# A change to a kernel

A Trainium2 kernel in raw Bass. Each change is traced through the code before it is run; then its result is given, and at the end why.

## The inputs

From the reference program:

~~~python
kernel_name = 'mk_dlrm_tower_d1_rec_r8_147a77'
~~~

The reference program's inputs, by name, type and shape:

~~~text
dense_ctx: float32 [512, 16]
ids: int32 [512, 16]
tbl_0: float32 [1250, 256]
tbl_1: float32 [1250, 256]
tbl_2: float32 [12500, 256]
tbl_3: float32 [1000, 256]
tbl_4: float32 [12500, 256]
tbl_5: float32 [1250, 256]
tbl_6: float32 [12500, 256]
tbl_7: float32 [1000, 256]
tbl_8: float32 [1250, 256]
tbl_9: float32 [1250, 256]
tbl_10: float32 [1250, 256]
tbl_11: float32 [12500, 256]
tbl_12: float32 [12500, 256]
tbl_13: float32 [1250, 256]
tbl_14: float32 [12500, 256]
tbl_15: float32 [12500, 256]
W_top1: float32 [64, 512]
b_top1: float32 [512]
W_top2: float32 [512, 256]
b_top2: float32 [256]
W_top3: float32 [256, 1]
L0_rec_Ws: float32 [3, 16, 256]
L0_rec_bs: float32 [3, 16]
~~~

## The kernel

This version passes the check below. Parts that the changes do not touch are left out, as marked.

~~~python
from contextlib import ExitStack
import numpy as np
import concourse.bass as bass
from concourse import mybir
F32 = mybir.dt.float32
I32 = mybir.dt.int32
ACT = mybir.ActivationFunctionType
AX = mybir.AxisListType
ALU = mybir.AluOpType
B, F, E = 512, 16, 256
P = 128
GB = P // F
NT = 4
UB = NT * GB
NU = B // UB
NV = 2
# ... lines 17 to 19 left out
NQ = 2
HB = UB // NQ
HC = P
CB = 2
SB = NQ * CB
NJ = 4
TR = P // NJ
PAIRS = F * (F - 1) // 2
COLS = PAIRS + F
YC = CB * COLS
NS = NU + 1
H1, H2 = 512, 256
HC1, HC2 = H1 // P, H2 // P
ROWS = 96
KROWS = ROWS + F + 1
VOCAB = [1250, 1250, 12500, 1000, 12500, 1250, 12500, 1000, 1250, 1250, 1250, 12500, 12500, 1250,
# ... lines 36 to 42 stand in the diff
DVE_SUMS = [(NU - 2, 0), (NU - 1, 1), (NU, 1)]
ACT_SUMS = STAGES[:STAGES.index((NU - 4, 0))] + [
# ... lines 45 to 61 stand in the diff
            return ctx.enter_context(nc.sbuf_tensor(name, shape, dt))
        def pb(name, shape):
            return ctx.enter_context(nc.psum_tensor(name, shape, F32))
        def sem(name):
            return ctx.enter_context(nc.semaphore(name))
        ids_sb = sb("ids_sb", [P, B // GB], I32)
        vocab_sb = sb("vocab_sb", [P, 3])
        idf = sb("idf", [P, B // GB])
        idw = sb("idw", [P, B // GB])
        idx = sb("idx", [P, B // GB], I32)
        X = sb("X", [P, NV, NT, E])
        XT = sb("XT", [P, NV, NQ, NC, HC])
        PR = sb("PR", [P, 2, NQ, NC, GB, COLS])
# ... lines 75 to 87 stand in the diff
        b0row_sb = sb("b0row_sb", [1, TR])
        minus_half = sb("minus_half", [1, CB * F])
        bias_sb = sb("bias_sb", [P, 3])
        floor_sb = sb("floor_sb", [P, 3])
        lifted_sb = sb("lifted_sb", [P, 3])
        bias2 = sb("bias2", [P, 1])
        w1_sb = sb("w1_sb", [KROWS, H1])
        w2_sb = sb("w2_sb", [P, HC1, H2])
# ... lines 96 to 103 stand in the diff
        YD = pb("YD", [P, 512])
        ZB = pb("ZB", [P, 512])
        zb = ZB[:, 0:2 * SB * F].rearrange("q (b g) -> q b g", g=F)
        mask_g_ps = ZB[:, P:P + F]
        ids_in = sem("ids_in")
        vocab_in = sem("vocab_in")
# ... lines 110 to 113 left out
        weights_in = sem("weights_in")
        dense_in = sem("dense_in")
# ... lines 116 to 119 left out
        minus_half_ready = sem("minus_half_ready")
        gathered = [[sem(f"gathered{v}{q}") for q in range(NQ)] for v in range(NV)]
# ... lines 122 to 126 left out
        u_ready = sem("u_ready")
        u_read = sem("u_read")
        y_ready = sem("y_ready")
        z0_ready = sem("z0_ready")
        mask_ready = sem("mask_ready")
        zx_ready = sem("zx_ready")
        zb_ready = sem("zb_ready")
        prod_ready = sem("prod_ready")
        act_summed = sem("act_summed")
        dve_summed = sem("dve_summed")
        pool_step = sem("pool_step")
# ... lines 138 to 144 stand in the diff
        output = sem("output")
# ... lines 146 to 153 stand in the diff
            if not isinstance(value, int) or value > 0:
                eng.wait_ge(s, value)
        def halves_filled(n):
            return NQ * (n + 1)
        def dve_done(n, h=NQ - 1):
            if isinstance(n, int) and n <= 0:
# ... lines 160 to 166 stand in the diff
            return STAGES.index(half) + 1 + (STAGES.index(half) > STAGES.index((NU - 1, 0))) + part
        def piece(s, part=None):
            return NU - 1 + PIECES.index((s, part)) if isinstance(s, int) and s >= NU - 2 else s + 1
        def piece_blocks(s, part=None):
            return PIECE_BLOCKS[PIECES.index((s, part))] if s >= NU - 2 else stage_blocks(s)
        def wait_sums(eng, half):
            if half in ACT_SUMS:
                eng.wait_ge(act_summed, ACT_SUMS.index(half) + 1)
            if half in DVE_SUMS:
                eng.wait_ge(dve_summed, DVE_SUMS.index(half) + 1)
            if half in FOLDS:
                eng.wait_ge(fold_summed, FOLDS.index(half) + 1)
# ... lines 179 to 192 stand in the diff
            if isinstance(s, int) and s >= NU - 2 and part != 1:
                return T_bank[0][0][:, 0:P].rearrange("q (b g) -> q b g", g=F)
            return zb
        def u_psum(n, l):
# ... lines 197 to 225 stand in the diff
            sp.dma_start(ids_sb[:], ids).then_inc(ids_in, 16)
            sp.dma_start(ident_sb[:], ident).then_inc(ident_in, 16)
            sp.dma_start(bias_sb[:], bias).then_inc(bias_in, 16)
            for tile, src in ((w1l_sb, w1l), (w2l_sb, w2l), (w0_sb, w0), (mask_g_sb, mask_g),
                              (b0row_sb, b0row)):
                sp.dma_start(tile[:], src).then_inc(consts_in, 16)
# ... lines 232 to 249 stand in the diff
            pr = pr[:, :, first:first + F // 2 * h].rearrange("q n (k f g) -> q n k f g", f=h, g=h)
            if (f0, f1) == (0, h):
                pr = pr.rearrange("q n k f g -> q n k (f g)")
            else:
                pr = pr[:, :, 0, f0:f1, :]
# ... lines 255 to 257 left out
            return eng.tensor_tensor(pr, x0.broadcast_to(shape), x1.broadcast_to(shape), ALU.mult)
        def views(n, qs):
            if len(qs) == NQ:
                return (PR[:, n % 2, :, :, :, :].rearrange("q h c b s -> q (h c b) s"),
                        T[:, n % 2, :, :, :].rearrange("q h c n -> q (h c n)"),
                        XT[:, n % NV, :, :, :].rearrange("q h c n -> q (h c n)"))
            h = qs[0]
            return (PR[:, n % 2, h, :, :, :].rearrange("q c b s -> q (c b) s"),
                    T[:, n % 2, h, :, :].rearrange("q c n -> q (c n)"),
                    XT[:, n % NV, h, :, :].rearrange("q c n -> q (c n)"))
        @block.gpsimd
        def _(pool):
            def gather(n):
                wait(pool, transposed, halves_filled(n - NV))
                for g in range(NT):
                    pool.indirect_dma_start(
                        out=X[:, n % NV, g, :], out_offset=None, in_=table,
                        in_offset=bass.IndirectOffsetOnAxis(
                            ap=idx[:, NT * n + g:NT * n + g + 1], axis=0),
                    ).then_inc(gathered[n % NV][g // 2], 16)
# ... lines 278 to 286 stand in the diff
                    pr, _, x = views(n, qs)
                    multiply(nc.gpsimd, pr, x, x, (8, 0, pool_rows(n))).then_inc(pool_products, 1)
                if n < NU - 2:
                    gather(n + 2)
            pool.wait_ge(bias_in, 16)
            step = 0
            for s, l in FOLDS:
                b0 = act_share((s, l))
                q = prod[:, s % NPR, SB * l + b0:SB * (l + 1), :, :].rearrange("q b f g -> q b (f g)")
                if (s, l) == FOLDS[0]:
                    pool.wait_ge(prod_ready, outer_done((s, l)))
                    pool.tensor_scalar(q, q, bias_sb[:, l + 1:l + 2], 0.0, ALU.add, ALU.max)\
                        .then_inc(pool_step, 1)
                    step += 1
                    pool.wait_ge(pool_step, step)
                else:
                    pool.wait_ge(relu_ready, FOLDS.index((s, l)))
                pool.tensor_tensor(q[:, :, 0:P], q[:, :, 0:P], q[:, :, P:2 * P], ALU.add)\
                    .then_inc(pool_step, 1)
                step += 1
                pool.wait_ge(pool_step, step)
                pool.tensor_tensor(q[:, :, 0:P // 2], q[:, :, 0:P // 2], q[:, :, P // 2:P], ALU.add)\
                    .then_inc(folded, 1)
        @block.scalar
        def _(act):
            def fill(n, qs=(0, 1)):
                act.wait_ge(transposed, NQ * n + qs[-1] + 1)
                wait(act, dve_products, dve_done(n - NV))
                wait(act, pool_products, pool_done(n - NV))
                wait(act, u_ready, n - NV + 1)
                _, t, x = views(n, qs)
                act.activation(x, t, ACT.Copy).then_inc(xt_ready, len(qs))
            def square(n):
                wait(act, y_ready, 2 * (n - 1))
                act.wait_ge(xt_ready, halves_filled(n))
                pr, _, x = views(n, (0, 1))
                act.activation(pr[:, :, PAIRS:COLS], x.rearrange("q (n f) -> q n f", f=F), ACT.Square,
                               scale=ROOT_HALF).then_inc(squared, 1)
            def read_u(n, ls=(0, 1)):
                at = n * P
                if n == NU - 1:
                    l = ls[0]
                    act.wait_ge(u_ready, NU + l)
                    at += 3 * SB * F * l
                    act.activation(U[:, at:at + SB * F], u_psum(n, l), ACT.Copy).then_inc(u_read, 1)
                    return
                act.wait_ge(u_ready, n + 1 + (n == NU - 2))
                act.activation(U[:, at:at + 3 * P].rearrange("q (k w) -> q k w", k=2)[:, :, 0:SB * F],
                               YD[:, 0:P].rearrange("q (k w) -> q k w", k=2), ACT.Copy)\
                    .then_inc(u_read, 1)
            def sum_y(n, h):
                act.wait_ge(y_ready, 2 * n + h + 1)
                for b in range(CB):
                    y = Y[:, h, b * COLS:(b + 1) * COLS]
                    k = CB * h + b
                    last = act.activation(y, y, ACT.Relu, bias=bias2[:], scale=2.0,
                                          accum_out=zz[:, n, k:k + 1])
                last.then_inc(z0_ready, 1)
            def sum_prod(half, part=None):
# ... lines 346 to 348 left out
                for b in part or mine:
                    if half == (NU - 1, 0) and b == CB:
                        act.wait_ge(prod_ready, outer_done(half, 1))
                    q = prod[:, s % NPR, SB * l + b, :, :]
                    last = act.activation(q, q, ACT.Relu, bias=bias_sb[:, l + 1:l + 2],
                                          accum_out=sum_to(half)[:, b:b + 1])
                if b == mine[-1]:
                    last.then_inc(act_summed, 1)
            def relu_prod(half):
                s, l = half
# ... lines 359 to 394 stand in the diff
            act.wait_ge(bias_in, 16)
# ... lines 396 to 423 stand in the diff
            sum_y(NU - 2, 1)
            sum_prod((NU - 3, 0), [1, 2, 3])
            sum_prod((NU - 4, 1), [2])
            sum_y(NU - 1, 0)
            sum_prod((NU - 2, 0))
            sum_prod((NU - 4, 1), [3])
            sum_y(NU - 1, 1)
# ... lines 431 to 451 stand in the diff
            def link(ins):
                chain[0] += 1
                ins.then_inc(dve_step, 1)
                dve.wait_ge(dve_step, chain[0])
            dve.wait_ge(ids_in, 16)
            dve.wait_ge(vocab_in, 16)
            for cols in (slice(0, NT), slice(NT, B // GB)):
                link(dve.tensor_scalar(idw[:, cols], ids_sb[:, cols], 0.0, vocab_sb[:, 0:1], ALU.is_lt,
                                       ALU.mult))
                link(dve.scalar_tensor_tensor(out=idf[:, cols], in0=idw[:, cols],
                                              scalar=vocab_sb[:, 1:2], in1=ids_sb[:, cols],
                                              op0=ALU.add, op1=ALU.add))
# ... lines 464 to 469 stand in the diff
                .then_inc(bias2_ready, 1)
            dve.tensor_scalar(floor_sb[:], bias_sb[:], -1.0, None, ALU.mult).then_inc(floors_ready, 1)
            dve.tensor_scalar(lifted_sb[:], bias_sb[:], float(F * F), None, ALU.mult)\
                .then_inc(floors_ready, 1)
            dve.wait_ge(floors_ready, 2)
            def spread_z(s, part=None):
                b0, b1 = piece_blocks(s, part)
                if s < NU and b0 < SB:
                    dve.wait_ge(z0_ready, 2 * s + (1 if b1 == CB else 2))
                if s >= 1 and b1 > SB:
                    wait_sums(dve, (s - 1, 0))
                wait(dve, zb_ready, s if part is None and s < NU else
                     max(piece(*p) for p, (c0, c1) in zip([(NU - 3, None)] + PIECES, [(0, 2 * SB)] + PIECE_BLOCKS)
                         if c0 < b1 and b0 < c1 and piece(*p) < piece(s, part)))
                nb = b1 - b0
                dve.tensor_tensor(
                    zx[:, b0:b1, :],
                    zz[:, s, b0:b1].rearrange("q (b x) -> q b x", x=1).broadcast_to([P, nb, F]),
                    (mask_g_sb[:] if (s, part) == (NU - 1, 0) else mask_g_ps).rearrange("q (x g) -> q x g", x=1).broadcast_to([P, nb, F]),
                    ALU.mult).then_inc(zx_ready, 1)
            def outer(s, ls, part=None):
# ... lines 491 to 493 left out
                dve.wait_ge(zb_ready, piece(s, part))
                dve.wait_ge(u_read, min(s + 1, NU + (s == NU)))
                b0, b1 = SB * ls[0], SB * (ls[-1] + 1)
                if s == NU - 1 and ls == [0]:
                    b0, b1 = CB * part, CB * (part + 1)
                nb = b1 - b0
                dve.tensor_tensor(
                    prod[:, s % NPR, b0:b1, :, :],
                    stage_u(s)[:, b0:b1, :].rearrange("q b (f x) -> q b f x", x=1)
                    .broadcast_to([P, nb, F, F]),
                    zb_of(s, part)[:, b0:b1, :].rearrange("q b (x g) -> q b x g", x=1)
                    .broadcast_to([P, nb, F, F]), ALU.mult).then_inc(prod_ready, len(ls))
            def sum_prod(half):
                s, l = half
                dve.wait_ge(prod_ready, outer_done(half))
                for b in range(act_share(half), SB):
                    q = prod[:, s % NPR, SB * l + b, :, :].rearrange("q f g -> q (f g)")
                    last = dve.tensor_scalar(q, q, floor_sb[:, l + 1:l + 2], lifted_sb[:, l + 1:l + 2],
                                             ALU.max, ALU.add, accum_out=sum_to(half)[:, b:b + 1])
                last.then_inc(dve_summed, 1)
            def sum_fold(half):
# ... lines 515 to 517 left out
                q = prod[:, s % NPR, SB * l + b0:SB * (l + 1), :, :].rearrange("q b f g -> q b (f g)")
                dve.tensor_reduce(sum_to(half)[:, b0:SB], q[:, :, 0:P // 2], axis=AX.X, op=ALU.add)\
# ... lines 520 to 523 left out
            for n in range(NU):
                wait(dve, y_ready, 2 * (n - 1))
                left = [(8, pool_rows(n), 8)] if pool_rows(n) < 8 else []
                if n == 0:
                    for q in range(NQ):
                        dve.wait_ge(xt_ready, q + 1)
                        for rect in [(4, 0, 4)] + left + [(2, 0, 2), (1, 0, 1)]:
                            last = products(n, [q], rect)
                        last.then_inc(dve_products, 1)
                elif n < NU - 1:
# ... lines 534 to 565 left out
            outer(NU - 1, [0], 1)
            outer(NU - 1, [1], 1)
            sum_fold((NU - 3, 1))
            spread_z(NU)
            sum_prod((NU - 1, 1))
# ... lines 571 to 584 stand in the diff
                wait(pe, xt_ready, halves_filled(n - 2))
                wait(pe, dve_products, dve_done(n - 2))
                for h in hs:
                    pe.wait_ge(gathered[v][h], 32 * r + 32)
                    for c in range(NC):
                        last = pe.transpose(
                            T[:, v, h, c, :],
                            X[:, v, 2 * h:2 * h + 2, :].rearrange("q g (e c) -> q c (g e)", c=NC)
                            [:, c, :], ident_sb[:])
                    last.then_inc(transposed, 1)
            def layer_u(n, v, ls=(0, 1)):
                pe.wait_ge(xt_ready, halves_filled(n))
                if len(ls) == 2:
                    wait(pe, u_read, n)
                for l in ls:
                    for c in range(NC):
                        for j in range(NJ):
                            last = pe.matmul(
                                u_psum(n, l)[TR * j:TR * j + TR, :], (w1l_sb, w2l_sb)[l][:, c, :],
                                XT[:, v, :, c, CB * F * j:CB * F * (j + 1)],
                                start=c == 0, stop=c == NC - 1)
                last.then_inc(u_ready, 1)
            def contract(n, v, h, spreads=()):
                pe.wait_ge(dve_products, dve_done(n, h))
                wait(pe, pool_products, pool_done(n, h))
                pe.wait_ge(squared, n + 1)
                wait(pe, z0_ready, 2 * (n - 1) + h + 1)
                for c in range(NC):
                    if c >= NC - len(spreads):
                        spread_rows(*spreads[c - NC])
                    for j in range(NJ):
                        pe.matmul(
                            Y[TR * j:TR * j + TR, h, 0:YC], w0_sb[:, c, :],
                            PR[:, v, h, c, CB * j:CB * (j + 1), :].rearrange("q b s -> q (b s)"),
                            start=c == 0, stop=False)
                for j in range(NJ):
                    out_d = Y[TR * j:TR * j + TR, h, 0:YC].rearrange("q (b s) -> q b s", b=CB)
                    last = pe.matmul(out_d[:, :, PAIRS:COLS], b0row_sb[:],
                                     minus_half[:].rearrange("q (b f) -> q b f", b=CB),
                                     start=False, stop=True)
                last.then_inc(y_ready, 1)
            def spread_rows(s, part=None):
                b0, b1 = piece_blocks(s, part) if isinstance(s, int) else (0, 2 * SB)
                pe.wait_ge(zx_ready, piece(s, part))
                if not isinstance(s, int):
                    pe.wait_ge(prod_ready, 2 * s - 1)
                elif s == NU:
                    pe.wait_ge(prod_ready, outer_done((NU - 1, 0), 0))
                elif s == NU - 1:
                    pe.wait_ge(prod_ready, outer_done((s - 1, part)))
                elif s >= 1 and part != 0:
# ... lines 636 to 706 stand in the diff
            pe.wait_ge(minus_half_ready, 1)
            pe.matmul(mask_g_ps, ident_sb[:], mask_g_sb[:], start=True, stop=True).then_inc(mask_ready, 1)
            transpose(1, 1, 0, (0,))
            keep_busy(ZB[:, 2 * P:3 * P], 4)
            contract(0, 0, 0)
            transpose(1, 1, 0, (1,))
            layer_u(0, 0)
            contract(0, 0, 1)
            transpose(2, 0, 1)
# ... lines 716 to 734 stand in the diff
            spread_rows(NU - 3)
            contract(NU - 2, 1 - last, 1)
            contract(NU - 1, last, 0, [(NU - 2, 0)])
# ... lines 738 to 785 stand in the diff
    p = np.arange(P)
    first = np.concatenate([[0], np.cumsum(VOCAB)[:-1]])
    vocab = np.stack([np.tile(v, GB) for v in (np.array(VOCAB), first, first + np.array(VOCAB) - 1)],
                     axis=1).astype(f32)
    def stationary(l):
        w = np.zeros((2, EH, NC, 2, F), f32)
        for h in range(2):
# ... lines 793 to 799 stand in the diff
    for l in range(3):
# ... lines 801 to 809 stand in the diff
        "sel": sel,
        "w0": stationary(0), "w1l": stationary(1), "w2l": stationary(2),
        "b0row": np.tile(bs[0], 2)[None, :],
        "bias": np.stack([np.tile(b, P // F) for b in bs], axis=1),
        "w1": w1,
# ... lines 815 to 820 stand in the diff
    import concourse.bacc as bacc
    from concourse.bass_utils import run_bass_kernel_spmd
    nc = bacc.Bacc("TRN2", target_bir_lowering=False, num_devices=1)
    arrays, args = {}, {}
    for name, v in layout(inputs).items():
        v = np.ascontiguousarray(v)
# ... lines 827 to 829 left out
    out = nc.dram_tensor("out_0", (1, B), F32, kind="ExternalOutput").ap()
    build(nc, out=out, **args)
    r = run_bass_kernel_spmd(nc, [arrays], core_ids=[0])
    return r.results[0]["out_0"].reshape(B, 1)
~~~

## The check

Each version is built for the chip and then run in the instruction-level simulator with its race detector on. The run must end, and the outputs must be finite and agree with the reference within bounds. A version can fail by a data race, a semaphore race, a deadlock, NaN or inf, wrong values, a read of memory that it has not written, or a refusal by the build. The simulator fills memory that was never written with NaN and refuses most reads of bytes that still belong to an earlier tile.

## Change 1, to the kernel above

~~~diff
--- before.py
+++ after.py
@@ -36,7 +36,8 @@
          12500, 12500]
 FIRST_PAIR = {8: 0, 4: 64, 2: 96, 1: 112}
 ROOT_HALF = float(np.sqrt(np.float32(0.5)))
-POOL_ROWS = {0: 0, NU - 1: 8}
+POOL_FIRST = 2
+POOL_ROWS = {8: 5, 9: 5, 10: 5, 11: 5, 12: 5, 13: 5, NU - 1: 8}
 STAGES = [(s, l) for s in range(NU + 1) for l in range(2) if 0 <= s - l < NU]
 ACT_SHARE = {(NU - 2, 0): 2, (NU - 1, 1): 2, (NU, 1): 2, (NU - 3, 1): 0, (NU - 2, 1): 0}
 FOLDS = [(NU - 3, 1), (NU - 2, 1)]
@@ -45,17 +46,20 @@
     (NU - 4, 0), (NU - 3, 0), (NU - 2, 0), (NU - 4, 1), (NU - 1, 0), (NU - 1, 1), (NU, 1)]
 PIECES = [(NU - 2, 0), (NU - 2, 1), (NU - 1, 0), (NU - 1, 1), (NU, None)]
 PIECE_BLOCKS = [(0, SB), (SB, 2 * SB), (0, CB), (CB, 2 * SB), (SB, 2 * SB)]
-CHUNKS = [(0, 2), (2, 4), (4, 6), (6, 8), (8, 10), (10, 12), (12, 16)]
-LAST = len(CHUNKS) - 1
-FIRST = 5
-PW = 2 * UB
-LOOP = range(FIRST + 2, NU - 1)
+PC = 4
+NK = NU // PC
+PW = PC * UB
+LAST = NK - 1
+FLOW = 2
+FIRST = 7
+LOOP = range(3, FIRST)
+TOWER_LOOP = range(FIRST, NU - 1)
 def pool_rows(n):
-    return POOL_ROWS.get(n, 4)
+    return POOL_ROWS.get(n, 4) if n >= POOL_FIRST else 0
 def act_share(half):
     return ACT_SHARE.get(half, SB)
 def build(nc, table, ids, vocab, ident, mask_g, spread, sel, w0, w1l, w2l, b0row, bias,
-          w1, w2, b2, w3, dense, out):
+          w1, w2, b2, w3, b2row, w3row, dense, out):
     ctx = ExitStack()
     with ctx:
         def sb(name, shape, dt=F32):
@@ -75,13 +79,12 @@
         U = sb("U", [P, (NS + 2) * 2 * SB * F])
         zz = sb("zz", [P, NS + 1, 2 * SB])
         z2 = sb("z2", [P, NU, SB])
-        pair = sb("pair", [P, 3, 2, SB])
         zx = sb("zx", [P, 2 * SB, F])
         prod = sb("prod", [P, NPR, 2 * SB, F, F])
         ident_sb = sb("ident_sb", [P, P])
         mask_g_sb = sb("mask_g_sb", [P, F])
         spread_sb = sb("spread_sb", [P, P])
-        sel_sb = sb("sel_sb", [P, 2 * NJ, TR])
+        sel_sb = sb("sel_sb", [P, P // F, TR])
         w0_sb = sb("w0_sb", [P, NC, TR])
         w1l_sb = sb("w1l_sb", [P, NC, TR])
         w2l_sb = sb("w2l_sb", [P, NC, TR])
@@ -96,8 +99,13 @@
         b2_sb = sb("b2_sb", [P, HC2])
         w3_sb = sb("w3_sb", [P, HC2])
         H = sb("H", [KROWS, B])
-        h1 = sb("h1", [P, 3, HC1, P])
-        h2 = sb("h2", [P, 3, HC2, P])
+        h1 = sb("h1", [P, 2, HC1, PW])
+        h2 = sb("h2", [P, HC2, PW])
+        b2row_sb = sb("b2row_sb", [1, H2])
+        ones = sb("ones", [1, PW])
+        w3row_sb = sb("w3row_sb", [P, H2])
+        weighted = sb("weighted", [P, H2])
+        y_last = sb("y_last", [PW, 1])
         y_sb = sb("y_sb", [1, B])
         T = pb("T", [P, 2, NQ, NC, HC])
         Y = pb("Y", [P, 2, 512])
@@ -138,7 +146,8 @@
         relu_ready = sem("relu_ready")
         folded = sem("folded")
         fold_summed = sem("fold_summed")
-        paired = sem("paired")
+        zeroed = sem("zeroed")
+        h_in = sem("h_in")
         selected = sem("selected")
         hidden1 = sem("hidden1")
         hidden2 = sem("hidden2")
@@ -146,8 +155,8 @@
         h_ready = sem("h_ready")
         h1_ready = sem("h1_ready")
         h1_dve = sem("h1_dve")
+        last_done = sem("last_done")
         h2_ready = sem("h2_ready")
-        h2_dve = sem("h2_dve")
         y_done = sem("y_done")
         stored = sem("stored")
         def wait(eng, s, value):
@@ -160,7 +169,7 @@
                 return 1 + h if n == 0 else 0
             return NU + 1 + h if isinstance(n, int) and n == NU - 1 else n + 2
         def pool_done(n, h=NQ - 1):
-            return NU - 1 + h if isinstance(n, int) and n == NU - 1 else n
+            return n + 1 - POOL_FIRST + (h if isinstance(n, int) and n == NU - 1 else 0)
         def stage_blocks(s):
             return (SB if s == NU else 0), (SB if s == 0 else 2 * SB)
         def outer_done(half, part=0):
@@ -179,14 +188,11 @@
         def sum_to(half):
             s, l = half
             return zz[:, s + 1, SB:2 * SB] if l == 0 else z2[:, s - 1, :]
-        def sums_of(n0, n1):
+        def sums_of(k):
+            n0, n1 = PC * k, PC * (k + 1)
             return zz[:, n0:n1, 0:SB], zz[:, n0 + 1:n1 + 1, SB:2 * SB], z2[:, n0:n1, :]
         def stage_u(s):
             return U[:, s * P:(s + 1) * P].rearrange("q (b f) -> q b f", f=F)
-        def samples(k):
-            return slice(CHUNKS[k][0] * UB, CHUNKS[k][1] * UB)
-        def width(k):
-            return (CHUNKS[k][1] - CHUNKS[k][0]) * UB
         T_bank = [[T[:, p, q, :, :].rearrange("q c n -> q (c n)") for q in range(NQ)]
                   for p in range(2)]
         def zb_of(s, part=None):
@@ -197,29 +203,20 @@
             if isinstance(n, int) and n == NU - 1:
                 return T_bank[0][1][:, 0:SB * F] if l else YD[:, 4 * P - SB * F:4 * P]
             return YD[:, SB * F * l:SB * F * (l + 1)]
-        def in_flow(k):
-            return k < LAST - 1
-        def selected_psum(k):
-            return YD[0:ROWS, P:P + width(k)]
-        def hidden1_psum(k):
-            w = width(k)
-            banks = [YD[:, P:]] if in_flow(k) else [T_bank[1][0]] if k < LAST else [Y[:, 0, :], Y[:, 1, :]]
-            return [b[:, 0:HC1 // len(banks) * w].rearrange("q (c n) -> q c n", n=w) for b in banks]
+        def hidden1_psum(k, half):
+            bank = (YD[:, P:], YD[:, P:]) if k < FLOW else (YD[:, P:], T_bank[1][1]) if k < LAST else \
+                (Y[:, 1, :], YD[:, P:])
+            return bank[half][:, 0:2 * PW].rearrange("q (c n) -> q c n", n=PW)
         def hidden2_psum(k, c):
-            w = width(k)
-            if in_flow(k):
-                return YD[:, P + w * (c + 1):P + w * (c + 2)]
-            return T_bank[1][c][:, 0:w] if k == LAST else T_bank[0][1][:, w * (c + 1):w * (c + 2)]
+            return YD[:, P + PW * c:P + PW * (c + 1)] if k < FLOW else T_bank[1][0][:, PW * c:PW * (c + 1)]
         def output_psum(k):
-            w = width(k)
-            if k < LAST - 2:
-                return YD[0:1, 3 * P:3 * P + w]
-            at = 2 * P + PW * (k - LAST + 2)
-            return T_bank[0][1][0:1, at:at + w]
+            return YD[0:1, 3 * P:4 * P] if k < FLOW else T_bank[0][1][0:1, 2 * P:3 * P]
+        selected_psum = Y[2 * TR:3 * TR, 0, 0:PW]
+        last_psum = T_bank[1][1][:, 2 * PW:2 * PW + H2]
         def h1_of(k, c):
-            return h1[:, 0 if in_flow(k) else k - LAST + 2, c, 0:width(k)]
-        def h2_of(k, c):
-            return h2[:, 0 if in_flow(k) else k - LAST + 2, c, 0:width(k)]
+            return h1[:, 1 if k == LAST else 0, c, :]
+        def columns(k):
+            return slice(PW * k, PW * (k + 1)) if isinstance(k, int) else bass.ds(PW * k, PW)
         block = ctx.enter_context(nc.Block())
         @block.sync
         def _(sp):
@@ -232,18 +229,31 @@
             sp.wait_ge(xt_ready, 1)
             sp.dma_start(spread_sb[:], spread).then_inc(spread_in, 16)
             sp.wait_ge(xt_ready, 2 * NQ)
-            for tile, src in ((sel_sb, sel), (w1_sb, w1), (w2_sb, w2), (b2_sb, b2), (w3_sb, w3)):
+            for tile, src in ((sel_sb, sel), (w1_sb, w1), (w2_sb, w2), (b2_sb, b2), (w3_sb, w3),
+                              (b2row_sb, b2row), (w3row_sb, w3row)):
                 sp.dma_start(tile[:], src).then_inc(weights_in, 16)
             sp.dma_start(H[ROWS:KROWS, :], dense).then_inc(dense_in, 16)
-            for k in range(LAST - 1):
-                sp.wait_ge(z0_ready, 2 * CHUNKS[k][1])
-                wait_sums(sp, (CHUNKS[k][1], 1))
-                wait(sp, selected, k)
-                for l, src in enumerate(sums_of(*CHUNKS[k])):
-                    sp.dma_start(pair[:, l, :, :], src).then_inc(paired, 16)
-            sp.wait_ge(y_done, len(CHUNKS))
-            sp.dma_start(out, y_sb[:]).then_inc(stored, 16)
-            sp.wait_ge(stored, 16)
+            sp.wait_ge(zeroed, 1)
+            def to_rows(k, l):
+                src = sums_of(k)[l]
+                for g in range(P // F):
+                    sp.dma_start(H[TR * l:TR * l + F, PW * k + SB * PC * g:PW * k + SB * PC * (g + 1)]
+                                 .rearrange("q (n b) -> q n b", b=SB), src[F * g:F * (g + 1), :, :])\
+                        .then_inc(h_in, 16)
+            for k in range(LAST):
+                wait_sums(sp, (PC * (k + 1), 1))
+                sp.wait_ge(z0_ready, 2 * PC * (k + 1))
+                for l in range(3):
+                    to_rows(k, l)
+            sp.wait_ge(z0_ready, 2 * NU)
+            to_rows(LAST, 0)
+            wait_sums(sp, (NU - 1, 0))
+            to_rows(LAST, 1)
+            sp.wait_ge(y_done, LAST)
+            sp.dma_start(out[:, 0:PW * LAST], y_sb[:, 0:PW * LAST]).then_inc(stored, 16)
+            sp.wait_ge(last_done, 1)
+            sp.dma_start(out[:, PW * LAST:B].rearrange("x (n y) -> (x n) y", y=1), y_last[:]).then_inc(stored, 16)
+            sp.wait_ge(stored, 32)
         def multiply(eng, pr, x0, x1, rect):
             h, f0, f1 = rect
             first = FIRST_PAIR[h]
@@ -278,9 +288,9 @@
             pool.wait_ge(index_ready, 1)
             gather(0)
             pool.wait_ge(index_ready, 2)
-            gather(1)
-            gather(2)
-            for n in range(1, NU):
+            for n in range(1, POOL_FIRST + 2):
+                gather(n)
+            for n in range(POOL_FIRST, NU):
                 wait(pool, y_ready, 2 * (n - 1))
                 for qs in ([[0], [1]] if n == NU - 1 else [[0, 1]]):
                     pool.wait_ge(xt_ready, NQ * n + qs[-1] + 1)
@@ -359,36 +369,26 @@
                 act.wait_ge(prod_ready, outer_done(half))
                 q = prod[:, s % NPR, SB * l + act_share(half):SB * (l + 1), :, :]
                 act.activation(q, q, ACT.Relu, bias=bias_sb[:, l + 1:l + 2]).then_inc(relu_ready, 1)
-            def read_selected(k):
-                act.wait_ge(selected, k + 1)
-                act.activation(H[0:ROWS, samples(k)], selected_psum(k), ACT.Copy).then_inc(h_ready, 1)
-            def read_hidden1(k, c=None):
-                act.wait_ge(hidden1, HC1 * k + HC1 // len(hidden1_psum(k)))
-                p, to = hidden1_psum(k)[0], h1[:, 0 if in_flow(k) else k - LAST + 2, :, 0:width(k)]
-                if c is not None:
-                    p, to = p[:, c, :], to[:, c, :]
-                act.activation(to, p, ACT.Relu).then_inc(h1_ready, 1)
+            def read_hidden1(k, half):
+                act.wait_ge(hidden1, 2 * k + half + 1)
+                act.activation(h1[:, 1 if k == LAST else 0, 2 * half:2 * half + 2, :], hidden1_psum(k, half),
+                               ACT.Relu).then_inc(h1_ready, 1)
             def read_hidden2(k, c):
-                act.wait_ge(hidden2, HC2 * k + (c + 1 if k == LAST else HC2))
-                act.activation(h2_of(k, c), hidden2_psum(k, c), ACT.Relu, bias=b2_sb[:, c:c + 1])\
+                act.wait_ge(hidden2, 2 * k + c + 1)
+                act.activation(h2[:, c, :], hidden2_psum(k, c), ACT.Relu, bias=b2_sb[:, c:c + 1])\
                     .then_inc(h2_ready, 1)
             def read_output(k):
                 act.wait_ge(output, k + 1)
-                act.activation(y_sb[:, samples(k)], output_psum(k), ACT.Copy).then_inc(y_done, 1)
-            def read_tower(n):
-                k = (n - FIRST) // 2
-                if (n - FIRST) % 2 == 0:
-                    if 0 <= k - 1:
-                        for c in range(HC2):
-                            read_hidden2(k - 1, c)
-                    if 0 <= k and in_flow(k):
-                        read_selected(k)
-                else:
-                    if 0 <= k - 1:
-                        act.wait_ge(hidden1, HC1 * (k + 1))
-                        read_output(k - 1)
-                    if 0 <= k and in_flow(k):
-                        read_hidden1(k)
+                act.activation(y_sb[:, columns(k)], output_psum(k), ACT.Copy).then_inc(y_done, 1)
+            def read_between(n):
+                k, part = (n - FIRST) // PC, (n - FIRST) % PC
+                if 0 <= k < FLOW and part >= 1:
+                    (read_hidden1(k, 1) if part == 1 else read_hidden2(k, part - 2))
+            def read_behind(n):
+                k, part = (n - FIRST) // PC, (n - FIRST) % PC
+                if 0 <= k < FLOW and part in (0, 3):
+                    act.wait_ge(u_ready, n + 1)
+                    (read_hidden1(k, 0) if part == 0 else read_output(k))
             act.dma_start(vocab_sb[:], vocab).then_inc(vocab_in, 16)
             fill(0, (0,))
             fill(0, (1,))
@@ -396,28 +396,31 @@
             act.wait_ge(bias2_ready, 1)
             for n in range(NU - 1):
                 if n >= 1:
+                    read_behind(n - 1)
                     read_u(n - 1)
-                if n == FIRST + 2:
-                    act.wait_ge(weights_in, 16 * 5)
-                read_tower(n - 1)
+                if n == FIRST:
+                    act.wait_ge(weights_in, 16 * 7)
                 if n >= 1:
                     sum_y(n - 1, 0)
+                if n >= 2:
+                    fill(n + 1)
+                read_between(n)
                 square(n)
                 if n == 0:
                     fill(1, (0,))
                     fill(1, (1,))
                 if n >= 1:
                     sum_y(n - 1, 1)
-                if 1 <= n < NU - 1:
-                    fill(n + 1)
+                if n == 1:
+                    fill(2)
                 for half in STAGES:
                     if half[0] == n - 2 and half != (NU - 4, 1):
                         sum_prod(half)
             sum_prod((NU - 4, 1), [0])
             square(NU - 1)
+            read_behind(NU - 2)
             read_u(NU - 2)
             read_u(NU - 1, (0,))
-            read_tower(NU - 2)
             sum_y(NU - 2, 0)
             sum_prod((NU - 4, 1), [1])
             sum_prod((NU - 3, 0), [0])
@@ -431,21 +434,18 @@
             read_u(NU - 1, (1,))
             relu_prod((NU - 2, 1))
             sum_prod((NU - 1, 0))
-            read_hidden2(LAST - 2, 0)
-            read_hidden2(LAST - 2, 1)
+            read_hidden1(LAST - 1, 0)
+            read_hidden1(LAST - 1, 1)
             sum_prod((NU - 1, 1))
-            read_selected(LAST - 1)
             sum_prod((NU, 1))
-            read_hidden1(LAST - 1)
-            read_output(LAST - 2)
-            read_selected(LAST)
-            read_hidden1(LAST, 0)
-            read_hidden1(LAST, 1)
+            act.wait_ge(selected, 1)
+            act.activation(H[2 * TR:3 * TR, columns(LAST)], selected_psum, ACT.Copy).then_inc(h_ready, 1)
             read_hidden2(LAST - 1, 0)
+            for c in range(2):
+                act.wait_ge(hidden1, 2 * LAST + 1)
+                act.activation(h1_of(LAST, c), hidden1_psum(LAST, 0)[:, c, :], ACT.Relu).then_inc(h1_ready, 1)
             read_hidden2(LAST - 1, 1)
-            read_hidden2(LAST, 0)
             read_output(LAST - 1)
-            read_output(LAST)
         @block.vector
         def _(dve):
             chain = [0]
@@ -464,6 +464,8 @@
                 dve.tensor_scalar(idx[:, cols], idf[:, cols], vocab_sb[:, 1:2], vocab_sb[:, 2:3],
                                   ALU.max, ALU.min).then_inc(index_ready, 1)
             dve.memset(minus_half[:], -0.5).then_inc(minus_half_ready, 1)
+            dve.memset(ones[:], 1.0).then_inc(minus_half_ready, 1)
+            dve.memset(H[0:ROWS, :], 0.0).then_inc(zeroed, 1)
             link(dve.memset(zz[:, 0, SB:2 * SB], 0.0))
             dve.wait_ge(bias_in, 16)
             dve.tensor_scalar(bias2[:], bias_sb[:, 0:1], 2.0, None, ALU.mult)\
@@ -571,14 +573,14 @@
             outer(NU, [1])
             sum_fold((NU - 2, 1))
             sum_prod((NU, 1))
-            dve.wait_ge(weights_in, 16 * 5)
-            dve.wait_ge(hidden1, HC1 * (LAST + 1))
-            for c in range(HC1 // 2):
-                dve.tensor_scalar(h1_of(LAST, HC1 // 2 + c), hidden1_psum(LAST)[1][:, c, :], 0.0, None, ALU.max)\
+            dve.wait_ge(weights_in, 16 * 7)
+            dve.wait_ge(hidden1, 2 * LAST + 2)
+            for c in range(2):
+                dve.tensor_scalar(h1_of(LAST, 2 + c), hidden1_psum(LAST, 1)[:, c, :], 0.0, None, ALU.max)\
                     .then_inc(h1_dve, 1)
-            dve.wait_ge(hidden2, HC2 * (LAST + 1))
-            dve.tensor_scalar(h2_of(LAST, 1), hidden2_psum(LAST, 1), b2_sb[:, 1:2], 0.0, ALU.add, ALU.max)\
-                .then_inc(h2_dve, 1)
+            dve.wait_ge(hidden2, 2 * LAST + 1)
+            dve.scalar_tensor_tensor(out=weighted[:], in0=last_psum, scalar=0.0, in1=w3row_sb[:], op0=ALU.max,
+                                     op1=ALU.mult, accum_out=y_last[:]).then_inc(last_done, 1)
         @block.tensor
         def _(pe):
             def transpose(n, v, r, hs=(0, 1)):
@@ -636,71 +638,64 @@
                     pe.wait_ge(prod_ready, outer_done((s - 1, min(s - 1, 1))))
                 pe.matmul(zb_of(s, part)[:, b0:b1, :], spread_sb[:], zx[:, b0:b1, :], start=True, stop=True)\
                     .then_inc(zb_ready, 1)
-            def select(to, l, src):
-                to = to[TR * l:TR * (l + 1), :].rearrange("q (m s b) -> q m s b", s=UB // (NQ * CB), b=CB)
-                for j in range(NJ):
-                    for h in range(2):
-                        last = pe.matmul(to[:, :, 4 * h + j, :], sel_sb[:, 2 * j + h, :],
-                                         src.rearrange("q n (d b) -> q n d b", b=CB),
-                                         start=True, stop=True)
-                return last
-            def select_chunk(to, layers):
-                for l, src in enumerate(layers):
-                    last = select(to, l, src)
+            def select(to, src):
+                to = to.rearrange("q (g n b) -> q g n b", n=PC, b=SB)
+                for g in range(P // F):
+                    last = pe.matmul(to[:, g, :, :], sel_sb[:, g, :], src, start=True, stop=True)
                 last.then_inc(selected, 1)
-            def first_hidden(k, cols):
-                w = 0 if not isinstance(k, int) else k
-                per = HC1 // len(hidden1_psum(w))
-                for c in range(HC1):
-                    pe.matmul(hidden1_psum(w)[c // per][:, c % per, :], w1_sb[:, c * P:(c + 1) * P],
-                              H[:, cols], start=True, stop=True).then_inc(hidden1, 1)
+            def first_hidden(k, half):
+                w = k if isinstance(k, int) else 0
+                for c in range(2):
+                    at = (2 * half + c) * P
+                    last = pe.matmul(hidden1_psum(w, half)[:, c, :], w1_sb[:, at:at + P], H[:, columns(k)],
+                                     start=True, stop=True)
+                last.then_inc(hidden1, 1)
             def second_hidden(k, c):
-                w = 0 if not isinstance(k, int) else k
+                w = k if isinstance(k, int) else 0
                 for q in range(HC1):
                     last = pe.matmul(hidden2_psum(w, c), w2_sb[:, q, c * P:(c + 1) * P], h1_of(w, q),
                                      start=q == 0, stop=q == HC1 - 1)
                 last.then_inc(hidden2, 1)
             def outputs(k):
-                w = 0 if not isinstance(k, int) else k
+                w = k if isinstance(k, int) else 0
                 for q in range(HC2):
-                    last = pe.matmul(output_psum(w), w3_sb[:, q:q + 1], h2_of(w, q), start=q == 0,
+                    last = pe.matmul(output_psum(w), w3_sb[:, q:q + 1], h2[:, q, :], start=q == 0,
                                      stop=q == HC2 - 1)
                 last.then_inc(output, 1)
-            def tower_select(n, k):
-                pe.wait_ge(u_read, n)
-                first = k if isinstance(k, int) else 1
-                if first == 0:
-                    pe.wait_ge(weights_in, 16 * 5)
-                    pe.wait_ge(dense_in, 16)
-                if first >= 1:
-                    pe.wait_ge(h1_ready, k)
-                if not isinstance(k, int) or in_flow(k):
-                    pe.wait_ge(paired, 16 * 3 * (k + 1))
-                    select_chunk(selected_psum(0), [pair[:, l, :, :] for l in range(3)])
-                if first >= 1:
-                    for c in range(HC2):
-                        second_hidden(k - 1, c)
-            def tower_hidden(n, k):
-                pe.wait_ge(u_read, n)
-                pe.wait_ge(h_ready, k + 1)
-                wait(pe, h2_ready, HC2 * k)
-                if not isinstance(k, int) or k >= 1:
-                    outputs(k - 1)
-                first_hidden(k, slice(PW * k, PW * (k + 1)) if isinstance(k, int)
-                             else bass.ds(PW * k, PW))
             def keep_busy(to, count):
                 for _ in range(count):
                     pe.matmul(to, ident_sb[:], ident_sb[:], start=True, stop=True)
             pe.wait_ge(ident_in, 16)
             keep_busy(ZB[:, 2 * P:3 * P], 10)
-            def step(n, v, r):
-                first = n if isinstance(n, int) else LOOP[0]
+            def step(n, v, r, k=None, part=None):
                 contract(n - 1, 1 - v, 0)
-                if first == 2:
+                if isinstance(n, int) and n == 2:
                     pe.wait_ge(spread_in, 16)
                 spread_rows(n - 2)
+                transpose(n + 1, 1 - v, r + v)
+                if part == 1:
+                    pe.wait_ge(h1_ready, 2 * k + 1)
+                    first_hidden(k, 1)
+                elif part in (2, 3):
+                    pe.wait_ge(h1_ready, 2 * k + 2)
+                    if part == 3:
+                        pe.wait_ge(h2_ready, 2 * k + 1)
+                    second_hidden(k, part - 2)
                 contract(n - 1, 1 - v, 1)
-                transpose(n + 1, 1 - v, r + v)
+                if part == 0:
+                    pe.wait_ge(weights_in, 16 * 7)
+                    pe.wait_ge(dense_in, 16)
+                    pe.wait_ge(h_in, 16 * 24 * (k + 1))
+                    pe.wait_ge(u_read, n)
+                    first_hidden(k, 0)
+                elif part == 1:
+                    pe.wait_ge(h1_ready, 2 * k + 2)
+                elif part == 2:
+                    pe.wait_ge(h2_ready, 2 * k + 1)
+                elif part == 3:
+                    pe.wait_ge(h2_ready, 2 * k + 2)
+                    outputs(k)
+                layer_u(n, v)
             transpose(0, 0, 0)
             keep_busy(ZB[:, 2 * P:3 * P], 8)
             pe.wait_ge(consts_in, 16 * 5)
@@ -716,19 +711,13 @@
             layer_u(1, 1)
             for n in range(2, LOOP[0]):
                 step(n, n % NV, n // NV)
-                if n == FIRST:
-                    tower_select(n, 0)
-                if n == FIRST + 1:
-                    tower_hidden(n, 0)
-                layer_u(n, n % NV)
             with nc.tensor.Fori(1, len(LOOP) // NV + 1) as i:
-                n = NV * i + FIRST
-                step(n, 1, i + FIRST // NV)
-                tower_select(n, i)
-                layer_u(n, 1)
-                step(n + 1, 0, i + FIRST // NV + 1)
-                tower_hidden(n + 1, i)
-                layer_u(n + 1, 0)
+                step(NV * i + 1, 1, i)
+                step(NV * i + 2, 0, i + 1)
+            with nc.tensor.Fori(0, len(TOWER_LOOP) // PC) as i:
+                for part in range(PC):
+                    n = FIRST + part
+                    step(PC * i + n, n % NV, PC // NV * i + n // NV, i, part)
             last = (NU - 1) % NV
             layer_u(NU - 1, last, (0,))
             contract(NU - 2, 1 - last, 0)
@@ -738,48 +727,33 @@
             contract(NU - 1, last, 1, [(NU - 2, 1), (NU - 1, 0)])
             layer_u(NU - 1, last, (1,))
             spread_rows(NU - 1, 1)
-            pe.wait_ge(h1_ready, LAST - 1)
-            for c in range(HC2):
-                second_hidden(LAST - 2, c)
+            pe.wait_ge(h_in, 16 * 24 * LAST)
+            pe.wait_ge(y_done, LAST - 1)
+            for half in range(2):
+                first_hidden(LAST - 1, half)
             spread_rows(NU)
-            pe.wait_ge(u_read, NU + 1)
-            pe.wait_ge(h2_ready, HC2 * (LAST - 1))
-            wait_sums(pe, (NU - 4, 1))
-            select_chunk(selected_psum(LAST - 1), sums_of(*CHUNKS[LAST - 1]))
-            outputs(LAST - 2)
-            pe.wait_ge(h_ready, LAST)
-            first_hidden(LAST - 1, samples(LAST - 1))
-            n0, n1 = CHUNKS[LAST]
-            to = selected_psum(LAST)
-            select(to, 0, zz[:, n0:n1, 0:SB])
-            wait_sums(pe, (NU - 1, 0))
-            select(to, 1, zz[:, n0 + 1:n1 + 1, SB:2 * SB])
+            pe.wait_ge(h1_ready, 2 * LAST)
+            second_hidden(LAST - 1, 0)
+            second_hidden(LAST - 1, 1)
+            pe.wait_ge(minus_half_ready, 2)
+            pe.matmul(last_psum, ones[:], b2row_sb[:], start=True, stop=False)
             for half in STAGES:
-                if half[1] == 1 and half[0] > n0:
+                if half[1] == 1 and half[0] > PC * LAST:
                     wait_sums(pe, half)
-            select(to, 2, z2[:, n0:n1, :]).then_inc(selected, 1)
-            pe.wait_ge(h1_ready, LAST)
-            pe.wait_ge(y_done, LAST - 1)
-            second_hidden(LAST - 1, 0)
-            pe.wait_ge(h_ready, LAST + 1)
-            first_hidden(LAST, samples(LAST))
-            second_hidden(LAST - 1, 1)
+            select(selected_psum, sums_of(LAST)[2])
+            pe.wait_ge(h_in, 16 * (24 * LAST + 16))
+            pe.wait_ge(h_ready, 1)
+            for half in range(2):
+                first_hidden(LAST, half)
             for q in range(HC1):
-                if q < HC1 // 2:
-                    pe.wait_ge(h1_ready, LAST + 1 + q)
+                if q < 2:
+                    pe.wait_ge(h1_ready, 2 * LAST + 1 + q)
                 else:
-                    pe.wait_ge(h1_dve, 1 + q - HC1 // 2)
-                for c in range(HC2):
-                    tile = pe.matmul(hidden2_psum(LAST, c), w2_sb[:, q, c * P:(c + 1) * P], h1_of(LAST, q),
-                                     start=q == 0, stop=q == HC1 - 1)
-                    if q == HC1 - 1:
-                        tile.then_inc(hidden2, 1)
-            pe.wait_ge(h2_ready, HC2 * LAST)
+                    pe.wait_ge(h1_dve, q - 1)
+                tile = pe.matmul(last_psum, h1_of(LAST, q), w2_sb[:, q, :], start=False, stop=q == HC1 - 1)
+            tile.then_inc(hidden2, 1)
+            pe.wait_ge(h2_ready, 2 * LAST)
             outputs(LAST - 1)
-            pe.wait_ge(h2_ready, HC2 * LAST + 1)
-            pe.wait_ge(h2_dve, 1)
-            pe.wait_ge(y_done, LAST)
-            outputs(LAST)
 def layout(inputs):
     f32 = np.float32
     a = {k: np.asarray(v) for k, v in inputs.items()}
@@ -793,7 +767,7 @@
             w[h, :, :, h, :] = a["L0_rec_Ws"][l].T.reshape(EH, NC, F)
         return w.reshape(P, NC, TR)
     group = p // F
-    sel = np.zeros((P, 2 * NJ, TR), f32)
+    sel = np.zeros((P, P // F, TR), f32)
     sel[p, group, p % F] = 1
     bs = a["L0_rec_bs"]
     w1 = np.zeros((KROWS, H1), f32)
@@ -801,9 +775,11 @@
         w1[TR * l:TR * l + F] = a["W_top1"][F * l:F * l + F]
     w1[ROWS:ROWS + F] = a["W_top1"][3 * F:]
     w1[ROWS + F] = a["b_top1"]
+    slot = np.arange(B).reshape(NK, P // F, PC, NQ, CB)
+    slot = slot.reshape(NK, NJ, 2, PC, NQ, CB).transpose(0, 3, 4, 2, 1, 5).reshape(B)
     return {
         "table": np.concatenate([a[f"tbl_{f}"] for f in range(F)], axis=0),
-        "ids": a["ids"].reshape(B // GB, P).T, "vocab": vocab,
+        "ids": a["ids"][slot].reshape(B // GB, P).T, "vocab": vocab,
         "ident": np.eye(P, dtype=f32),
         "mask_g": (p[:, None] % F == np.arange(F)).astype(f32),
         "spread": (group[:, None] == group[None, :]).astype(f32),
@@ -815,6 +791,7 @@
         "w2": a["W_top2"].reshape(H1 // P, P, H2).transpose(1, 0, 2),
         "b2": a["b_top2"].reshape(H2 // P, P).T,
         "w3": a["W_top3"].reshape(H2 // P, P).T,
+        "b2row": a["b_top2"][None, :], "w3row": np.tile(a["W_top3"].T, (P, 1)),
         "dense": np.concatenate([a["dense_ctx"].T, np.ones((1, B), f32)]),
     }
 def kernel(**inputs):
~~~

### Trace

1. Hunks in order.
- Constants: POOL_FIRST=2, new POOL_ROWS, PC=4, NK=4, PW=128, LAST=3, FLOW=2, FIRST=7, LOOP=range(3,7), TOWER_LOOP=range(7,15). With UB=32, NU=16.
- Tiles: `pair` removed; sel_sb is [P,8,TR]; h1, h2 reshaped; b2row_sb, ones, w3row_sb, weighted, y_last added.
- Semaphores: zeroed, h_in and last_done replace paired and h2_dve.
- pool_done, sums_of, the PSUM placement helpers.
- SP: 7 weight loads, H rows by DMA, two output stores.
- Pool: gathers 1..3 up front, loop from 2.
- ACT: tower readers, fill order, tail.
- DVE: memsets of ones and H, tail with an accumulating scalar_tensor_tensor.
- PE: select, tower, step order, loops, tail.
- Layout: slot permutation of ids, b2row, w3row.

2. Pool counts. pool_done(n)=n+1-2=n-1, so n=2 gives 1, n=14 gives 13, n=15 gives 14 and 15 for h=0,1. Pool increments once for n=2..14 (13), then twice. These agree. For n=0,1 the value is at most 0 and `wait(pool_products, ...)` skips it. Rows: pool_rows(0)=pool_rows(1)=0, so `left` becomes (8,0,8) on DVE for n=1, which is what n=0 already did. For n=8..13 DVE takes (8,5,8) and Pool (8,0,5): disjoint.

3. Pool gathers. gather(1), gather(2), gather(3) run up front; gather(n) waits transposed ≥ NQ*(n-1). gather(3) needs halves_filled(1)=4, both transposes 0 and 1. Loop n=2 does gather(4), up to gather(15) at n=13. All covered. Could gather(3) block something needed for transpose 1? Gathers 0 and 1 wait on nothing positive; gather(2) waits 2. No cycle.

4. Step order: transpose(n+1) is now in the middle of step n, before layer_u(n). T[v] was last read by fill(n-1) and by DVE's products(n-1); transpose waits xt_ready halves_filled(n-1) and dve_products dve_done(n-1), and the two close the PSUM reuse. The fill of n+1 is now issued by ACT before square(n). fill(n+1) overwrites XT slot (n+1)%2, i.e. that of n-1, with waits dve_done(n-1), pool_done(n-1), u_ready ≥ n. Square(n-1) is earlier on ACT, and fill(n+1) also waits for transposed, which PE raises for n+1 only after contract(n-1, ., 0) has waited squared ≥ n, so square(n-1) is complete. Does fill(n+1) on ACT wait on something behind it? It needs transposed ≥ 2(n+1)+2, which PE gives in step(n) after contract(n-1,·,0) and spread_rows(n-2). contract(n-1,h=0) needs squared ≥ n, done at ACT iteration n-1, and z0_ready ≥ 2(n-2)+1, from sum_y(n-2,0), done at iteration n-1. spread_rows(n-2) needs zx_ready, from DVE spread_z, which needs z0_ready 2(n-2)+2, iteration n-1, and sums of (n-3,0) at ACT iteration n-1. ACT before fill at iteration n: read_u(n-1), sum_y(n-1,0), needing y_ready 2(n-1)+1 from that contract. No cycle.

5. Part 0, n=7+4k: PE step waits u_read ≥ n before first_hidden(k,0), written into YD[:,P:]. read_u(n-1) gives u_read n, at ACT iteration n. Then layer_u(n) follows, YD in [0:P]. ACT reads half 0 in read_behind(n), iteration n+1, after waiting u_ready ≥ n+1: so no PE write in YD while ACT reads, until the next YD write. Step n+1 (part 1) first_hidden(k,1) waits h1_ready ≥ 2k+1, same bank. After it, contract to Y, then wait h1_ready ≥ 2k+2 before layer_u. read_between(n+1) does half 1, placed after fill(n+2), before square(n+1). fill(n+2) needs transpose in the same step, before first_hidden. Fine.
But read_u(n-1+1)=read_u(n) follows read_behind(n) in ACT order; both read YD. PE first_hidden(k,1) at step n+1 waits only h1_ready 2k+1, signalled by read_behind(n); read_u(n) is the next ACT instruction and reads YD[:,0:P]. Is there a bank collision: PE writes YD[:,P:] while ACT reads YD[:,0:P]? What orders them?

6. Test of that question. In step n+1, before first_hidden comes contract(n, ., 0), spread_rows(n-1), transpose(n+2), then the wait on h1_ready. Read_u(n) increments u_read to n+1. contract waits z0_ready 2(n-1)+1, older. spread_rows(n-1) waits zx_ready piece=n, i.e. spread_z(n-1), and prod_ready ≥ outer_done for stage n-2 (or 2s-1): outer(n-2) waits u_read ≥ n-1. transpose(n+2) waits xt_ready ≥ halves_filled(n)=2(n+1), fill(n), at ACT iteration n-1; and dve_done(n). None reaches u_read n+1. dve spread_z(n-1) waits z0_ready 2n: sum_y(n-1,1) in ACT iteration n, before read_behind(n) at iteration n+1. So no wait orders read_u(n) before first_hidden(k,1).ACT reads and PE writes one bank × quadrant with only queue timing between them, which the Trainium skill's PSUM page names a collision even at disjoint columns. So a possible bank conflict stands here. Part 2 is alike: second_hidden(k,0) waits h1_ready 2k+2 from ACT iteration n+1, while read_u(n+1) belongs to iteration n+2.

7. Part 3 and the end of the flow. output_psum(k) for k<2 is `YD[0:1, 3 * P:4 * P]`, columns 384..511. outputs(k) runs in step n=10 and n=14, after h2_ready ≥ 2k+2, then layer_u(n). ACT reads by read_behind(n) at iteration n+1, or, for n=14, after the loop: `square(NU - 1)`, then `read_behind(NU - 2)`. There k=(14-7)//4=1, part=3, so it waits u_ready ≥ 15 and runs read_output(1), reading YD[0:1,384:512].

8. What does PE do after step(14)? `layer_u(NU - 1, last, (0,))`, with u_psum(15,0) = `YD[:, 4 * P - SB * F:4 * P]` = columns 448..511, on partitions TR*j..TR*j+31, j=0..3. Row 0, columns 448..511, is the second half of output 1. Its waits: xt_ready ≥ halves_filled(15)=32, given by fill(15) in ACT iteration 14, before read_between(14), square(14) and square(15); and `if len(ls) == 2: wait(pe, u_read, n)` is skipped since len is 1. No wait names y_done or anything later than the output read.

9. Could an earlier PE wait cover it? The output it would guard is only made by outputs(1) in the same step, followed by layer_u(14) with u_read ≥ 14, which read_u(13) gives at iteration 14. read_behind(14) itself needs u_ready 15, raised by layer_u(14), so the read cannot begin until PE is at or past the start of layer_u(15,(0,)). Hence the write never has to follow the read. The kept read_u(14) waits u_ready 16 for just this reason (`n + 1 + (n == NU - 2)`), while read_behind uses plain n+1. The earlier output width was 64 columns at 384..447, clear of 448; the new width 128 reaches into it. `start=c == 0` also overwrites there, so output 1's last 64 samples may become U values.

10. Remaining places. SP waits zeroed before writing H rows 0..79; DVE zeroes H[0:96], dense goes to rows 96..112, disjoint. h_in totals 3·8·3 DMAs for k=0..2, then 16 more: PE's 16*(24*3+16) matches. to_rows(k) issues one wait, and PE waits on full totals after all, so intermediate counts with several DMAs in flight are relevant only for h_in thresholds at k; SP is held by wait_sums per chunk but not by completion. For k=0, h_in ≥ 384 could in principle count increments of k=1's DMAs, yet those are issued four stages later: an ordering the code does not state by a wait.

11. DVE tail: the scalar_tensor_tensor reads last_psum (PSUM) and w3row_sb (SBUF), one PSUM input, output in SBUF; legal. The bias enters through ones × b2row with start=True, with pe.wait minus_half_ready ≥ 2 and weights_in already met. ids permutation: position (k,m,s,h,j... ) is matched to select order `(g n b)`; g=2j+h, n, b = (NQ,CB). It is consistent with columns PW*k + 16g + 4n + b.

12. Weighing: step 9 is met on every schedule, since the overlapping write and the read are released by the same progress with no edge between them, on the same bytes and bank. Step 6's bank conflict occurs earlier but rests on disjoint columns. Step 10's semaphore concern is weaker. Wrong values would follow in one order, but the race detector should report the unordered PE write against the ACT read first. The forecast is a data race on YD.

Verdict before the run: it fails with a data race (chance of passing: 6 in 100).

### Result

The version failed with a data race.

~~~text
PsumBankConflict: PSUM bank conflict (core 0): PE WRITE(YD) and the earlier Activation READ(YD) both use PSUM bank 6, partitions 0-31, and nothing orders them: the earlier instruction is Activation instruction #101 and engine PE is only synchronized with Activation instructions through #100.
Prior Instruction I-622 : ACT Activation wait:S[u_ready]>=8 out=[dt.float32@U_set+896:[[2432, 128], [192, 2], [1, 64]]] in=[dt.float32@YD_set:[[512, 128], [1, 128]], 0, 1, 0] func=ActivationFunctionType.Copy  update:S[u_read]++1
Current Instruction I-1904 :  PE Matmult wait:S[h1_ready]>=R[PE_tmp_1901] out=[dt.float32@YD_set+128:[[512, 128], [1, 128]]] in=[dt.float32@H_set:R[PE_tmp_1814][[512, 113], [1, 128]], dt.float32@w1_sb_set+256:[[512, 113], [1, 128]]] start_tensor_calc=True stop_tensor_calc=True tile_size=(128, 128) tile_position=(0, 0) 
~~~

## Trying a fix

Step 6 found it: ACT #101 is `read_u(7)`, writing `U` at 896; PE's `h1_ready` wait reaches only #100. Parts 1 to 3 need `u_read` first. Step 9's overwrite needs `y_done`; step 10's unordered counts matter at the last chunk, where SP must wait `h_in`.

~~~diff
--- before.py
+++ after.py
@@ -246,4 +246,5 @@
                 for l in range(3):
                     to_rows(k, l)
+            sp.wait_ge(h_in, 16 * 24 * LAST)
             sp.wait_ge(z0_ready, 2 * NU)
             to_rows(LAST, 0)
@@ -674,4 +675,6 @@
                 spread_rows(n - 2)
                 transpose(n + 1, 1 - v, r + v)
+                if part in (1, 2, 3):
+                    pe.wait_ge(u_read, n)
                 if part == 1:
                     pe.wait_ge(h1_ready, 2 * k + 1)
@@ -720,4 +723,5 @@
                     step(PC * i + n, n % NV, PC // NV * i + n // NV, i, part)
             last = (NU - 1) % NV
+            pe.wait_ge(y_done, FLOW)
             layer_u(NU - 1, last, (0,))
             contract(NU - 2, 1 - last, 0)
~~~

`read_u(n - 1)` depends on the previous step's `layer_u`, and this step's `layer_u` already waits for the same count, so the earlier wait adds no cycle. `read_output(1)` needs only `layer_u(14)` and work released by step 14, so `y_done` reaches 2. SP's wait puts the last chunk's `h_in` increments after the 1152 that PE counts. The remaining risk is the rewritten tail, whose `YD` and `T` reuse has not run yet, and the left-out DVE loop. Chance of passing: 77 in 100.

The patched version passed the check.

The pass confirms the `u_read` wait, a real ordering that cures the reported fault and gives up the overlap of `read_u(n - 1)` with the hidden matmuls. The `y_done` wait likewise holds `layer_u(NU - 1, last, (0,))` behind `read_output(1)`. That hunk and SP's `h_in` wait follow from the code; no run tested either alone, so neither is proven. The patched version was not run on a chip.

## Why change 1 failed

The deciding rule is on the Trainium skill's PSUM page: two engines in one bank and quadrant at the same time collide even at disjoint columns, with an error and mostly wrong reads. The earlier kernel opened both `tower_select` and `tower_hidden` with `pe.wait_ge(u_read, n)`; the change kept that wait ahead of the hidden matmuls only in part 0. On a chip the result would be at risk if the two overlap in time; this was not run on one.

The trace in hindsight. Step 6 decided it: it names the reported pair and its reason, and the result settles its question.

Step 12 is false in its ranking, "step 9 is met on every schedule" above step 6, and in forecasting the same-bytes pair first. Step 6's missing edge is just as certain, and the disjoint-column pair was reported.

Step 10 is false in "an ordering the code does not state by a wait" and in "to_rows(k) issues one wait": `to_rows` holds no wait, and before each of chunks 0 to 2 SP waits for a sum count and for `z0_ready`. SP issues chunk 1 only after z0_ready 16, which needs y_ready 16 from PE step 8, behind the h_in 384 wait of step 7. The weak count is the tail's 1152: the DMAs of `to_rows(LAST, 0)` raise the same semaphore and were ordered neither after that wait nor after the increments it counts. The patched version has SP wait for 1152 first.

Step 9's second fault follows from the code but was not reported.

To carry over. When work on one PSUM bank is split over more steps, check that every later access there still waits for the other engine's last access to the same bank and quadrant, columns apart included; a semaphore raised by the instruction just before that access does not cover it.
